# A change to a kernel

A Trainium2 kernel in raw Bass. Each change is traced through the code before it is run; then its result is given, and at the end why.

## The inputs

From the reference program:

~~~python
kernel_name = 'mk_conv_attn_hybrid_d2_conv_nchw128_f0c822'
~~~

The reference program's inputs, by name, type and shape:

~~~text
x: float32 [8, 128, 48, 48]
L0_conv_Wq: float32 [128, 128]
L0_conv_bq: float32 [128]
L0_conv_Wk: float32 [128, 128]
L0_conv_bk: float32 [128]
L0_conv_Wv: float32 [128, 128]
L0_conv_bv: float32 [128]
L0_conv_se_w1: float32 [8, 128]
L0_conv_se_w2: float32 [128, 8]
L0_conv_gamma: float32 [1]
L1_ffn_router_w: float32 [128, 8]
L1_ffn_router_b: float32 [8]
L1_ffn_expert_w: float32 [8, 128, 128]
L1_ffn_expert_b: float32 [8, 128]
~~~

## The kernel

This version passes the check below. Parts that the changes do not touch are left out, as marked.

~~~python
import concourse.bass as bass
from concourse import mybir
from contextlib import ExitStack
F32 = mybir.dt.float32
F32R = mybir.dt.float32r
ALU = mybir.AluOpType
ACT = mybir.ActivationFunctionType
AX = mybir.AxisListType
B, C, NTOK = 8, 128, 48 * 48
E, RED = 8, 8
TILE = 128
NT = NTOK // TILE
BW = 3 * TILE
NB = NTOK // BW
TPB = BW // TILE
LW = 2 * BW
TPS = LW // 128
LB = NTOK // LW
CHUNK = 512
QC = [(a, min(CHUNK, NTOK - a)) for a in range(0, NTOK, CHUNK)]
EC = [(0, CHUNK), (CHUNK, 3 * CHUNK), (4 * CHUNK, NTOK - 4 * CHUNK)]
GN_EPS, LN_EPS = 1e-5, 1e-5
SHIFT = C / 2.0
LAG = 2
LAG0 = 3
PTS = 6
RING0 = 6
ROW_BUFFER = {(0, 0): 1, (0, 1): 0, (1, 0): 3, (1, 1): 2, (2, 0): 4, (2, 1): 4}
def piece_of(j):
    return next(u for u, (a, w) in enumerate(EC) if a <= j * TILE < a + w)
EARLIER_BLOCK = {1: {8: [('uln',)], 10: [('uapply',)], 13: [('ut',)], 16: [('router',)]}, 2: {1: [('gates',)]},
                 3: {6: [('expert', 0)], 9: [('scaled', 0)], 12: [('expert', 1)], 13: [('scaled', 1)]},
                 4: {4: [('expert', 2)], 9: [('scaled', 2)]}}
BASE_TILES = {(1, 9): [0], (2, 6): [1], (3, 6): [2], (4, 6): [3], (5, 6): [4], (5, 14): [5]}
IMAGE = {(4, 17): [('stat', 0)], (5, 4): [('stat', 1)], (5, 10): [('stat', 2), ('stat', 3)], (5, 12): [('stat', 4)], (6,
# ... lines 36 to 38 left out
def values(b, n, j):
    of = {0: (n - 2, [NT - 2]), 1: (n - 2, [NT - 1]), 2: (n - 2, []), NT - 1: (n - 1, [j - LAG0, j - LAG0 + 1])}
    m, tiles = of.get(j, (n - 1, [j - LAG0]))
    if m < 0:
        return []
    return [("pv", b, m, t) for t in tiles] + ([("oevac", b, m)] if NT - 1 in tiles else [])
# ... lines 45 to 84 left out
def statistics(b):
    return [("stat", b, m) for m in range(NB)] + [("gn_mean", b), ("gn_dev", b), ("gn_var", b), ("gn_norm", b),
                                                  ("se_in", b), ("se_out", b)]
def moe(b, m, norm, ut, router, experts):
    s = {router: [("router", b, m)], router + 1: [("gates", b, m)]}
    if ut is not None:
        merge(s, {ut: [("ut", b, m)]})
    if norm is not None:
        merge(s, {norm: [("uln", b, m)], norm + 1: [("uapply", b, m)]})
    for i, slot in enumerate(experts):
        s.setdefault(slot, []).append((("expert", "scaled")[i % 2], b, m, i // 2))
    return s
MOE_SLOTS = [(6, 9, 11, [13, 13, 15, 16, 17, 18]), (22, 25, 26, [28, 28, 31, 31, 32, 33]), (31, 34, 35,
             [37, 38, 39, 40, 41, 42]), (39, 42, 43, [45, 45, 46, 46, 47, 47]), (44, 48, 49, [50, 51, 51, 52, 52, 54])]
O1_SLOTS = [20, 29, 38, 40]
LAST_O1_SLOTS = [20, 23, 38, 40, 48, 56]
LAST_MOE_SLOTS = [(6, 9, 11, [13, 13, 15, 16, 17, 18]), (21, 24, 25, [26, 26, 28, 29, 30, 31]), (27, 32, 33,
                  [34, 35, 36, 37, 37, 39]), (39, 41, 42, [43, 43, 44, 44, 45, 45]), (43, 46, 47,
                  [48, 48, 49, 49, 50, 50]), (48, 51, 52, [57, 57, 58, 60, 60, 62]), (56, 59, 61,
                  [63, 63, 64, 64, 65, 65])]
PROJECT_SLOTS = {0: [('xg', 0)], 2: [('xg', 1)], 4: [('xg', 2)], 10: [('qproj', 0), ('vproj', 0)], 12: [('vproj', 1)],
                 18: [('vproj', 2)], 19: [('vproj', 3), ('qproj', 1)], 20: [('vproj', 4), ('vproj', 5)]}
EARLY_SLOTS = [([12, 14, 15, 16, 17], 17, [20, 21, 23]), ([21, 21, 23, 23, 24], 25, [25, 26, 29]), ([25, 26, 27, 27, 30], 31,
               [32, 34, 37])]
def one_block(b, w):
    return b + 1 == B and w >= (LB - 1) * NT
def source(b, w):
    if TPS <= w < 2 * TPS:
        return w - TPS, 0
    if NT + 2 * TPS <= w < NT + 3 * TPS and b + 1 < B:
        return w - NT - 2 * TPS, 1
    return None
def mirrored(b, w):
    if NT <= w < NT + TPS:
        return w - NT, 0
    if 2 * NT + TPS <= w < 2 * NT + 2 * TPS and b + 1 < B:
        return w - 2 * NT - TPS, 1
    return None
def slot_kind(b, w):
    return "m1" if mirrored(b, w) else "s1"
def early(b):
    s = {}
    for r, (banks, top, exps) in enumerate(EARLY_SLOTS):
        for c, slot in enumerate(banks):
            merge(s, {slot: [("score", b, 0, r, c)]})
        merge(s, {top: [("row_max", b, 0, r)]})
        for u, slot in enumerate(exps):
            merge(s, {slot: [("exp", b, 0, r, u)]})
    return s
def merge(slots, more):
    for slot, steps in more.items():
        slots.setdefault(slot, []).extend(steps)
SOON = ("expert", "scaled", "vproj", "qproj", "score", "row_max", "gates")
FIRST_BLOCK = {0: [('fold', 0)], 1: [('fold', 1)], 4: [('fold', 2), ('foldsplit',)]}
def first_stage():
    s = statistics(0)[:9]
    s.insert(s.index(("gn_mean", 0)) + 1, ("fuse", 0))
    s += [("xgnorm", 0, 0), ("xg", 0, 0), ("xgnorm", 0, 1), ("qproj", 0, 0), ("vproj", 0, 0), ("xg", 0, 1), ("xgnorm", 0, 2),
          ("score", 0, 0, 0, 0), ("xg", 0, 2), ("score", 0, 0, 0, 1), ("score", 0, 0, 0, 2), ("score", 0, 0, 0, 3),
          ("score", 0, 0, 0, 4), ("row_max", 0, 0, 0), ("exp", 0, 0, 0, 0)]
    rest = {8: [("gn_norm", 0)], 10: [("se_in", 0)], 13: [("se_out", 0)], 14: [("spread", 0)]}
    merge(rest, {j: [("vproj", 0, m)] for j, m in {6: 1, 7: 2, 8: 3, 10: 4, 12: 5}.items()})
    return s + [step for j in range(len(QC), NT)
                for step in (attention0(0, 0, j) if j > len(QC) else []) + rest.get(j, [])]
# ... lines 149 to 157 left out
    for m, slot in enumerate(LAST_O1_SLOTS if b + 1 == B else O1_SLOTS):
# ... lines 159 to 189 left out
PLAN = first_stage() + [step for b in range(B) for step in batch(b)]
RAISES = {
# ... lines 192 to 209 left out
    "router": ["ring_full", "logit_max_ready"], "gates": ["gate_exp_ready", "gates_ready"],
    "expert": ["ring_full", "expert_added"], "scaled": ["ring_full", "terms_ready", "terms_paired", "tile_added"],
}
LAST = {"score": "score_ready", "s1": "p1_exp_ready", "o1evac": "o1_chan_ready", "o1half": "o1_chan_ready", "fold": "bias_left", "gn_dev": "gn_dev_ready", "gn_var": "gn_var_ready", "se_in": "se_hidden_ready", "se_out": "se_exp_ready",
        "fuse": "fused_ready", "vproj": "v_lo_ready", "rows": "base_rows_ready",
        "qproj": "q_lo_ready", "pt": "pt_lo_ready", "ot": "o_added", "tnt": "tnt_lo_ready", "o1t": "o1_added",
        "ut": "u_lo_ready", "router": "logit_max_ready", "expert": "expert_added", "scaled": "terms_ready"}
CHAINED = {"stat": 1, "gn_dev": 2, "se_out": 6, "rowsum": 3, "ot": 2, "ln": 6, "o1add": 5, "uln": 6, "router": 8, "gates": 3,
           "expert": 3, "lnapply": 2, "uapply": 2}
LAST_BLOCK, LAST_TILE = (B - 1, NB - 1), ("scaled", B - 1, NB - 1, TPB - 1)
def linked(step):
    return 4 if step == LAST_TILE else CHAINED.get(step[0], 0)
def count():
    order, links, total = {name: {} for names in RAISES.values() for name in names}, {}, 0
    for step in PLAN:
        for name in RAISES[step[0]]:
            order[name][step] = len(order[name]) + 1
        links[step] = total
        total += linked(step)
    return order, links
ORDER, LINKS = count()
RING = list(ORDER["ring_full"])
def ring_order(left):
    order = [0, 1, 2, 3, 4, RING0, RING0 + 1]
    turn = -left % len(order)
    return order[turn:] + order[:turn]
def ring_banks():
    free = [RING0, RING0 + 1, 0, 1, 2, 3, 4]
    had, bank, before = {}, {}, {}
    ring_index = {step: i for i, step in enumerate(RING)}
    ordered = -1
    for step in PLAN:
        kind, b = step[0], step[1]
# ... lines 243 to 256 left out
        if step in ORDER["ring_full"]:
# ... lines 258 to 262 left out
RING_BANK, BANK_BEFORE = ring_banks()
def build(nc, x, tokens, wqkv, channel, se, ew, eb, y):
    ctx = ExitStack()
    with ctx:
        def sb(name, shape, dt=F32):
            return ctx.enter_context(nc.sbuf_tensor(name, shape, dt))
        ps = ctx.enter_context(nc.psum_tensor("ps", [128, 8, 512], F32))
# ... lines 270 to 284 left out
        rw_pair = sb("rw_pair", [128, 2, E], F32R)
        ew_hi = sb("ew_hi", [128, E * 128], F32R)
        ew_lo = sb("ew_lo", [128, E * 128], F32R)
        x_chan = sb("x_chan", [128, NTOK])
        t_tok = sb("t_tok", [128, NT, 128])
        rows_src = sb("rows_src", [128, 2, 128])
# ... lines 291 to 310 left out
        acc = sb("acc", [128, 2, TPB, 128])
        o_chan = sb("o_chan", [128, BW])
        p_rows = row_space[:, 0:5 * NTOK].rearrange("p (s w) -> p s w", s=5)
        terms = p_rows[:, 2, LW:LW + 2 * 5 * 128].rearrange("p (s a w) -> p s a w", s=2, a=5)
        keep = sb("keep", [128, TPS - 1, LW])
# ... lines 316 to 322 left out
        FOLD = E * 128 + E
        fold_w = t_tok[:, 0:9, :].rearrange("p t w -> p (t w)")[:, 0:FOLD]
        fold_b = t_tok[:, 9:18, :].rearrange("p t w -> p (t w)")[:, 0:FOLD]
        ew_stage, rw_stage = fold_w[:, 0:E * 128], fold_w[:, E * 128:FOLD]
# ... lines 327 to 345 left out
        logits = sb("logits", [128, TPB, E])
# ... lines 347 to 353 left out
        gates = sb("gates", [128, 2, TPB, E])
        def signal(name):
            return ctx.enter_context(nc.semaphore(name))
        gn_stats_ready = signal("gn_stats_ready")
        ring_full = signal("ring_full")
# ... lines 359 to 364 left out
        xg_norm_ready = signal("xg_norm_ready")
        xg_hi_ready = signal("xg_hi_ready")
        xg_lo_ready = signal("xg_lo_ready")
        rows_spread = signal("rows_spread")
# ... lines 369 to 378 left out
        q_lo_ready = signal("q_lo_ready")
# ... lines 380 to 383 left out
        pt_lo_ready = signal("pt_lo_ready")
        pv_done = signal("pv_done")
        o_chan_ready = signal("o_chan_ready")
        o_added = signal("o_added")
# ... lines 388 to 400 left out
        o1_added = signal("o1_added")
# ... lines 402 to 405 left out
        u_lo_ready = signal("u_lo_ready")
        logit_max_ready = signal("logit_max_ready")
        gate_exp_ready = signal("gate_exp_ready")
        gates_ready = signal("gates_ready")
        expert_added = signal("expert_added")
        terms_ready = signal("terms_ready")
        terms_paired = signal("terms_paired")
        tile_added = signal("tile_added")
# ... lines 414 to 421 left out
        e_hi_ready = signal("e_hi_ready")
        e_split = signal("e_split")
        w_hi_ready = signal("w_hi_ready")
        w_lo_ready = signal("w_lo_ready")
        vector_chain = signal("vector_chain")
        y_stored = [signal(f"y_stored{i}") for i in range(2)]
        signals = {s.name: s for s in (score_ready, p1_exp_ready, o1_chan_ready, base_rows_ready, fused_ready, bias_left, expert_added, terms_ready, gn_dev_ready, gn_var_ready,
                                       logit_max_ready, o_added, o1_added, pt_lo_ready, q_lo_ready,
# ... lines 430 to 432 left out
        FOLD_PARTS = [(0, 512), (512, 1024), (1024, FOLD)]
        def at(sem, *step):
            return ORDER[sem.name][step]
        def ring_bank(step):
            return ps[:, RING_BANK[step], :]
        def row_part(n, r, a, w):
            if r == TPB - 1 and n % 2 and a >= EC[-1][0]:
                return row_space[:, 5 * NTOK + a - EC[-1][0]:5 * NTOK + a - EC[-1][0] + w]
            return p_rows[:, ROW_BUFFER[r, n % 2], a:a + w]
        def with_bias(step):
            return ring_bank(step)[:, 0:TPB * 130].rearrange("p (t w) -> p t w", w=130)
        def kept(t, which):
            if t < TPS - 1:
                return keep[:, t, :]
            return t_late[:, :, :].rearrange("p t w -> p (t w)") if which else p_rows[:, ROW_BUFFER[2, 0], 0:LW]
        def exponentials(b, w):
            return kept(*source(b, w)) if source(b, w) else p1_f[:, w % 2, :]
        def filled(step):
            return at(ring_full, *step)
        def chained(step, links):
            return LINKS[step] + links
        def term_of(b, m, k, i):
            if ("scaled", b, m, k) == LAST_TILE:
                return keep[:, 0, i * 128:(i + 1) * 128]
            if m == 4:
                slot = k if b + 1 == B else k % 2
                return x_chan[:, (slot * 5 + i) * 128:(slot * 5 + i + 1) * 128]
            return terms[:, (m + k) % 2, i, :]
        def residual(m, k):
            return t_tok[:, TPB * m + k, :] if m < 4 else t_late[:, TPB * (m - 4) + k, :]
        def tile_before(b, m, k, distance):
            if ("scaled", b, m, k) == LAST_TILE:
                return None
            if (b, m) == (B - 1, 4):
                distance = 3
            t = (b * NB + m) * TPB + k - distance
            return (t // (NB * TPB), t // TPB % NB, t % TPB) if t >= 0 else None
        def u_high(b, m):
            return q_hi[:, 0, :] if (b, m) == LAST_BLOCK else u_hi[:, :]
        def u_low(b, m):
            return q_lo[:, 0, :] if (b, m) == LAST_BLOCK else u_lo[:, :]
        def tiled(ap):
            return ap.rearrange("p (t w) -> p t w", w=128)
        @block.sync
        def _(sp):
            def load(b, u):
                cols = slice(u * LW, (u + 1) * LW)
                sp.dma_start(x_chan[:, cols], x[b][:, cols]).then_inc(x_loaded[u], 16)
# ... lines 481 to 483 left out
            load(0, 2)
            sp.dma_start(biases[:, 0:4], channel).then_inc(biases_loaded, 16)
            sp.dma_start(se_sb[:, :], se).then_inc(se_loaded, 16)
            sp.dma_start(fold_b, eb).then_inc(fold_loaded, 16)
            sp.dma_start(fold_w, ew).then_inc(fold_loaded, 16)
            def load_tokens(b, u):
                tiles = slice(0, 4 * TPB) if u == 0 else slice(4 * TPB, NT)
                sp.dma_start(t_tok[:, tiles, :], tokens[b][:, tiles, :]).then_inc(tokens_loaded[u], 16)
            sp.wait_ge(e_split, 2)
            load_tokens(0, 0)
            load_tokens(0, 1)
            def store(b, mb):
                sp.wait_ge(tile_added, at(tile_added, "scaled", b, mb, TPB - 1))
                sp.dma_start(y[b, mb], acc[:, mb % 2, :, :]).then_inc(y_stored[mb % 2], 16)
            for b in range(B):
                if b + 1 < B:
                    sp.wait_ge(xg_norm_ready, at(xg_norm_ready, "xgnorm", b, LB - 1))
                    if b:
                        sp.wait_ge(tile_added, at(tile_added, "scaled", b - 1, 4, TPB - 1))
                    for u in range(LB):
                        load(b + 1, u)
# ... lines 505 to 519 left out
        def _(pool):
# ... lines 521 to 538 left out
            def take(step):
                kind, b = step[0], step[1]
                if kind == "gn_var":
                    pool.wait_ge(gn_var_ready, at(gn_var_ready, *step))
                    pool.tensor_tensor(grstd, gve, minus_half[:, 0:1], ALU.pow).then_inc(gn_rstd_ready, 1)
                if kind == "baset":
                    m = step[2]
                    t = t_tok[:, TPB * m:TPB * (m + 1), :]
                    shape = [128, TPB, 128]
                    pool.wait_ge(base_rows_ready, at(base_rows_ready, "rows", b, 0))
                    pool.wait_ge(tokens_loaded[m // 4], 16 * (b + 1))
                    pool.tensor_tensor(t, t, base_rows[:, 0, :].unsqueeze(1).broadcast_to(shape), ALU.mult)\
                        .then_inc(base_scaled, 1)
                    pool.wait_ge(base_scaled, at(base_scaled, *step))
                    pool.tensor_tensor(t, t, base_rows[:, 1, :].unsqueeze(1).broadcast_to(shape), ALU.add)\
                        .then_inc(base_tok_ready, 1)
                if kind == "ln":
                    pool.wait_ge(ln_var_ready, at(ln_var_ready, *step))
                    pool.tensor_tensor(ln_rs[:, :], ln_ve[:, :], minus_half[:, :], ALU.pow).then_inc(ln_rstd_ready, 1)
                if kind == "scaled" and step != LAST_TILE:
                    m, k = step[2:]
                    term = [term_of(b, m, k, i) for i in range(5)]
                    total, paired = acc[:, m % 2, k, :], at(terms_paired, *step) * 4 - 4
                    pool.wait_ge(terms_ready, at(terms_ready, *step))
                    pool.tensor_tensor(term[0], term[0], term[1], ALU.add).then_inc(terms_paired, 1)
                    pool.tensor_tensor(term[2], term[2], term[3], ALU.add).then_inc(terms_paired, 1)
                    pool.wait_ge(expert_added, at(expert_added, "expert", b, m, k))
                    pool.tensor_tensor(total, total, term[4], ALU.add).then_inc(terms_paired, 1)
                    pool.wait_ge(terms_paired, paired + 2)
                    pool.tensor_tensor(term[0], term[0], term[2], ALU.add).then_inc(terms_paired, 1)
                    pool.wait_ge(terms_paired, paired + 4)
                    pool.tensor_tensor(total, total, term[0], ALU.add).then_inc(tile_added, 1)
                if kind == "uln":
                    pool.wait_ge(u_var_ready, at(u_var_ready, *step))
                    pool.tensor_tensor(u_rs[:, :], u_ve[:, :], minus_half[:, :], ALU.pow).then_inc(u_rstd_ready, 1)
# ... lines 574 to 576 left out
        def _(act):
# ... lines 578 to 582 left out
            def take(step):
# ... lines 584 to 603 left out
                elif kind == "vproj":
                    m = step[2]
                    act.wait_ge(ring_full, filled(step))
                    if m == 0 and b:
                        act.wait_ge(pv_done, at(pv_done, "pv", b - 1, NB - 1, NT - 1))
                    act.activation(v_hi[:, TPB * m:TPB * (m + 1), :], with_bias(step)[:, :, 0:128], ACT.Copy)\
                        .then_inc(v_hi_ready, 1)
                elif kind == "foldsplit":
                    act.wait_ge(bias_folded, 1)
                    act.activation(rw_pair[:, 0, :], rw_stage, ACT.Copy).then_inc(e_hi_ready, 1)
                    act.activation(ew_hi[:, :], ew_stage, ACT.Copy).then_inc(e_hi_ready, 1)
                elif kind == "qproj":
                    n = step[2]
                    if not b and not n:
                        act.wait_ge(fused_ready, 3)
                    act.wait_ge(ring_full, filled(step))
                    act.activation(q_hi[:, n % 2, :], ring_bank(step)[:, 0:BW], ACT.Identity,
                                   bias=biases[:, 5:6]).then_inc(q_hi_ready, 1)
# ... lines 622 to 693 left out
                elif kind == "o1evac":
                    ib = step[2]
                    act.wait_ge(pv1_done, at(pv1_done, "pv1", b, ib * NT + NT - 1))
                    if ib >= 2:
                        act.wait_ge(ring_full, filled(("o1t", b, 2 * (ib - 2) + 1)))
                    act.activation(o1_chan[ib % 2].rearrange("p (s w) -> p s w", s=2), ps[:, 4:6, 0:BW],
                                   ACT.Copy).then_inc(o1_chan_ready, 1)
                elif kind == "ut":
                    act.wait_ge(ring_full, filled(step))
                    act.activation(u_high(b, step[2]), ring_bank(step)[:, 0:BW], ACT.Identity,
                                   bias=plus_one[:, :]).then_inc(u_hi_ready, 1)
                elif kind == "gates":
                    act.wait_ge(logit_max_ready, at(logit_max_ready, "router", *step[1:]))
                    act.activation(gexp[:, :, :], centred[:, :, :], ACT.Exp).then_inc(gate_exp_ready, 1)
                elif kind == "scaled":
                    m, k = step[2:]
                    act.wait_ge(ring_full, filled(step))
                    if k == 0:
                        act.wait_ge(gates_ready, at(gates_ready, "gates", b, m))
                    earlier = tile_before(b, m, k, 2)
                    if earlier:
                        act.wait_ge(tile_added, at(tile_added, "scaled", *earlier))
                    for e in range(E // 2):
                        ins = act.activation(term_of(b, m, k, e), ring_bank(step)[:, e * 128:(e + 1) * 128],
                                             ACT.Identity, scale=gates[:, m % 2, k, E // 2 + e:E // 2 + e + 1])
                    ins.then_inc(terms_ready, 1)
            for step in PLAN:
                take(step)
        @block.vector
        def _(dve):
            dve.wait_ge(consts_made, 11)
            def take(step):
                kind, b = step[0], step[1]
                links = [0]
                def link(ins):
                    links[0] += 1
                    ins.then_inc(vector_chain, 1)
# ... lines 731 to 752 left out
                elif kind == "foldsplit":
# ... lines 754 to 756 left out
                    dve.wait_ge(e_hi_ready, 2)
                    dve.tensor_tensor(rw_pair[:, 1, :], rw_stage, rw_pair[:, 0, :], ALU.subtract).then_inc(e_split, 1)
                    dve.tensor_tensor(ew_lo[:, :], ew_stage, ew_hi[:, :], ALU.subtract).then_inc(e_split, 1)
                elif kind == "gn_dev":
                    dve.wait_ge(gn_stats_ready, at(gn_stats_ready, "gn_mean", b))
                    dve.wait_ge(ring_full, filled(step))
                    bank = ring_bank(step)[:, 0:1]
                    link(dve.tensor_copy(gmean, bank))
# ... lines 765 to 847 left out
                        dve.wait_ge(tile_added, at(tile_added, "scaled", b - 1, 3, TPB - 1))
# ... lines 849 to 952 left out
                elif kind == "o1add":
# ... lines 954 to 962 left out
                    for k in range(TPB):
# ... lines 964 to 966 left out
                        if k < TPB - 1:
                            link(ins)
                    ins.then_inc(o1_added, 1)
                elif kind == "ut":
                    dve.wait_ge(u_hi_ready, at(u_hi_ready, *step))
                    dve.scalar_tensor_tensor(out=u_low(b, step[2]), in0=ring_bank(step)[:, 0:BW], scalar=1.0,
                                             in1=u_high(b, step[2]), op0=ALU.add, op1=ALU.subtract).then_inc(u_lo_ready, 1)
                elif kind == "router":
                    m = step[2]
                    dve.wait_ge(ring_full, filled(step))
                    shape = [128, TPB, E]
                    link(dve.tensor_reduce(logits[:, :, :],
                                           ring_bank(step)[:, 0:TPB * 2 * E].rearrange("p (t h e) -> p t e h", h=2,
                                                                                       e=E), AX.X, ALU.add))
                    dve.wait_ge(vector_chain, chained(step, links[0]))
                    link(dve.tensor_reduce(lmax[:, :], logits[:, :, :], AX.X, ALU.max))
                    dve.wait_ge(vector_chain, chained(step, links[0]))
                    dve.tensor_tensor(centred[:, :, :], logits[:, :, :],
                                      lmax[:, :].unsqueeze(2).broadcast_to(shape),
                                      ALU.subtract).then_inc(logit_max_ready, 1)
                    own = logits[:, :, :].unsqueeze(3).broadcast_to([128, TPB, E, E])
                    other = logits[:, :, :].unsqueeze(2).broadcast_to([128, TPB, E, E])
# ... lines 989 to 1013 left out
                elif kind == "expert":
                    m, k = step[2:]
                    dve.wait_ge(ring_full, filled(step))
                    if k == 0:
                        dve.wait_ge(gates_ready, at(gates_ready, "gates", b, m))
                        if b or m >= 2:
                            dve.wait_ge(y_stored[m % 2], 16 * (b * (NB // 2) + m // 2))
                    earlier = tile_before(b, m, k, 2)
                    if earlier:
                        dve.wait_ge(tile_added, at(tile_added, "scaled", *earlier))
                    sums = acc[:, m % 2, k, :], term_of(b, m, k, 4)
                    for e in range(E // 2):
                        term = ring_bank(step)[:, e * 128:(e + 1) * 128]
                        gate = gates[:, m % 2, k, e:e + 1]
                        if e >= 2:
                            dve.wait_ge(vector_chain, chained(step, links[0] - 1))
                        if e == 1:
                            ins = dve.tensor_scalar(sums[1], term, gate, None, ALU.mult)
# ... lines 1032 to 1035 left out
                        if e < E // 2 - 1:
                            link(ins)
                    ins.then_inc(expert_added, 1)
                elif step == LAST_TILE:
                    m, k = step[2:]
                    term = [term_of(b, m, k, i) for i in range(5)]
                    total = acc[:, m % 2, k, :]
                    dve.wait_ge(expert_added, at(expert_added, "expert", b, m, k))
                    link(dve.tensor_tensor(total, total, term[4], ALU.add))
                    dve.wait_ge(terms_ready, at(terms_ready, *step))
                    link(dve.tensor_tensor(term[0], term[0], term[1], ALU.add))
                    link(dve.tensor_tensor(term[2], term[2], term[3], ALU.add))
                    dve.wait_ge(vector_chain, chained(step, links[0]))
                    link(dve.tensor_tensor(term[0], term[0], term[2], ALU.add))
                    dve.wait_ge(vector_chain, chained(step, links[0]))
                    dve.tensor_tensor(total, total, term[0], ALU.add).then_inc(tile_added, 1)
                assert links[0] == linked(step), (kind, links[0])
            for step in PLAN:
                take(step)
        @block.tensor
        def _(pe):
            pe.wait_ge(consts_made, 11)
            def three(out, lhs_hi, lhs_lo, rhs_hi, rhs_lo, start=True, stop=True):
                pe.matmul(out, lhs_hi, rhs_hi, start=start, stop=False)
                pe.matmul(out, lhs_hi, rhs_lo, start=False, stop=False)
                return pe.matmul(out, lhs_lo, rhs_hi, start=False, stop=stop)
            def wait_ring(step):
                for earlier in BANK_BEFORE[step]:
                    kind, *rest = earlier
                    pe.wait_ge(signals[LAST[kind]], at(signals[LAST[kind]], {"o1t": "o1add"}.get(kind, kind), *rest))
            def wait_slot(b, w):
                if mirrored(b, w):
                    pe.wait_ge(p1_lo_ready, at(p1_lo_ready, "p1low", b, w))
                else:
                    pe.wait_ge(p1_exp_ready, at(p1_exp_ready, "s1", b, w))
            def transpose3(step, src):
                wait_ring(step)
                for k in range(TPB):
                    ins = pe.transpose(ring_bank(step)[:, k * 128:(k + 1) * 128], src(k), ident[:, :])
                ins.then_inc(ring_full, 1)
            def project(out, m):
                cols = slice(m * BW, (m + 1) * BW)
                return three(out, fused_hi[:, :], fused_lo[:, :], xg_hi[:, cols], xg_lo[:, cols])
            def take(step):
# ... lines 1080 to 1225 left out
                elif kind == "ut":
                    pe.wait_ge(u_tok_ready, at(u_tok_ready, "uapply", b, step[2]))
                    transpose3(step, lambda k: u_tok[:, k, :])
                elif kind == "router":
                    m = step[2]
                    if not b and not m:
                        pe.wait_ge(e_split, 2)
                    pe.wait_ge(u_lo_ready, at(u_lo_ready, "ut", b, m))
                    wait_ring(step)
                    for k in range(TPB):
                        tile = slice(k * 128, (k + 1) * 128)
                        out = ring_bank(step)[:, k * 2 * E:(k + 1) * 2 * E]
                        pe.matmul(out, u_low(b, m)[:, tile], rw_pair[:, :, :], start=True, stop=False)
                        ins = pe.matmul(out, u_high(b, m)[:, tile], rw_pair[:, :, :], start=False, stop=True)
                    ins.then_inc(ring_full, 1)
                elif kind in ("expert", "scaled"):
                    m, k = step[2:]
                    half = kind == "scaled"
                    wait_ring(step)
                    tile = slice(k * 128, (k + 1) * 128)
                    cols = slice(half * 512, (half + 1) * 512)
                    out = ring_bank(step)
                    three(out, u_high(b, m)[:, tile], u_low(b, m)[:, tile], ew_hi[:, cols], ew_lo[:, cols]).then_inc(ring_full, 1)
            for step in PLAN:
                take(step)
_INS = ["x", "tokens", "wqkv", "channel", "se", "ew", "eb"]
def kernel(x, L0_conv_Wq, L0_conv_bq, L0_conv_Wk, L0_conv_bk, L0_conv_Wv, L0_conv_bv, L0_conv_se_w1, L0_conv_se_w2,
# ... lines 1253 to 1256 left out
    def rows(a):
        return np.broadcast_to(np.asarray(a, dtype=np.float32).reshape(1, -1), (C, np.asarray(a).size))
# ... lines 1259 to 1274 left out
    for name in _INS:
        arrays[name] = np.ascontiguousarray(laid[name])
        args.append(nc.dram_tensor(name, arrays[name].shape, F32, kind="ExternalInput").ap())
    out = nc.dram_tensor("y", (B, NB, TILE, BW), F32, kind="ExternalOutput").ap()
# ... lines 1279 to 1283 left out
~~~

## The check

Each version is built for the chip and then run in the instruction-level simulator with its race detector on. The run must end, and the outputs must be finite and agree with the reference within bounds. A version can fail by a data race, a semaphore race, a deadlock, NaN or inf, wrong values, a read of memory that it has not written, or a refusal by the build. The simulator fills memory that was never written with NaN and refuses most reads of bytes that still belong to an earlier tile. The race detector takes semaphore waits and drains, with what follows from them, as order. Queue order serves between TensorE's matmuls and transposes, except in the row-tile case below; on another engine it does not order a compute instruction's write after an earlier compute instruction's read, whatever the distance. It also counts as data races, when nothing orders them, two engines on one PSUM bank and 32-partition quadrant, reads included; two matmuls from different row tiles of one tiling mode into one bank and quadrant; and two Pool instructions in which different Q7 cores both read or both write the same 16 partitions, the cores being counted from each operand's start partition. A wait on an engine's compute instruction covers its earlier compute instructions. Most reads of SBUF or PSUM bytes last written under another tensor's name are refused, padding included.

## Change 1, to the kernel above

~~~diff
--- before.py
+++ after.py
@@ -28,7 +28,8 @@
 ROW_BUFFER = {(0, 0): 1, (0, 1): 0, (1, 0): 3, (1, 1): 2, (2, 0): 4, (2, 1): 4}
 def piece_of(j):
     return next(u for u, (a, w) in enumerate(EC) if a <= j * TILE < a + w)
-EARLIER_BLOCK = {1: {8: [('uln',)], 10: [('uapply',)], 13: [('ut',)], 16: [('router',)]}, 2: {1: [('gates',)]},
+EARLIER_BLOCK = {1: {8: [('uln',)], 10: [('uapply',)], 13: [('ut',)], 15: [('mix', 0)], 16: [('mix', 1)], 17: [('mix', 2), ('router',)]},
+                 2: {1: [('gates',)]},
                  3: {6: [('expert', 0)], 9: [('scaled', 0)], 12: [('expert', 1)], 13: [('scaled', 1)]},
                  4: {4: [('expert', 2)], 9: [('scaled', 2)]}}
 BASE_TILES = {(1, 9): [0], (2, 6): [1], (3, 6): [2], (4, 6): [3], (5, 6): [4], (5, 14): [5]}
@@ -85,8 +86,11 @@
 def statistics(b):
     return [("stat", b, m) for m in range(NB)] + [("gn_mean", b), ("gn_dev", b), ("gn_var", b), ("gn_norm", b),
                                                   ("se_in", b), ("se_out", b)]
-def moe(b, m, norm, ut, router, experts):
-    s = {router: [("router", b, m)], router + 1: [("gates", b, m)]}
+def moe(b, m, norm, ut, mixes, experts):
+    s = {}
+    for k, slot in enumerate(mixes):
+        s.setdefault(slot, []).append(("mix", b, m, k))
+    merge(s, {mixes[-1]: [("router", b, m)], mixes[-1] + 1: [("gates", b, m)]})
     if ut is not None:
         merge(s, {ut: [("ut", b, m)]})
     if norm is not None:
@@ -94,18 +98,20 @@
     for i, slot in enumerate(experts):
         s.setdefault(slot, []).append((("expert", "scaled")[i % 2], b, m, i // 2))
     return s
-MOE_SLOTS = [(6, 9, 11, [13, 13, 15, 16, 17, 18]), (22, 25, 26, [28, 28, 31, 31, 32, 33]), (31, 34, 35,
-             [37, 38, 39, 40, 41, 42]), (39, 42, 43, [45, 45, 46, 46, 47, 47]), (44, 48, 49, [50, 51, 51, 52, 52, 54])]
+MOE_SLOTS = [(6, 9, [10, 11, 11], [13, 13, 15, 16, 17, 18]), (22, 24, [25, 26, 26], [28, 28, 31, 31, 32, 33]),
+             (31, 34, [35, 35, 36], [38, 38, 39, 40, 41, 42]), (39, 42, [43, 43, 44], [46, 46, 47, 48, 49, 49]),
+             (44, 49, [50, 50, 51], [52, 53, 53, 54, 54, 55])]
 O1_SLOTS = [20, 29, 38, 40]
 LAST_O1_SLOTS = [20, 23, 38, 40, 48, 56]
-LAST_MOE_SLOTS = [(6, 9, 11, [13, 13, 15, 16, 17, 18]), (21, 24, 25, [26, 26, 28, 29, 30, 31]), (27, 32, 33,
-                  [34, 35, 36, 37, 37, 39]), (39, 41, 42, [43, 43, 44, 44, 45, 45]), (43, 46, 47,
-                  [48, 48, 49, 49, 50, 50]), (48, 51, 52, [57, 57, 58, 60, 60, 62]), (56, 59, 61,
-                  [63, 63, 64, 64, 65, 65])]
+LAST_MOE_SLOTS = [(6, 9, [10, 11, 11], [13, 13, 15, 16, 17, 18]), (21, 24, [25, 25, 26], [28, 28, 29, 30, 31, 31]),
+                  (27, 32, [33, 33, 34], [35, 36, 36, 37, 38, 39]), (39, 41, [42, 42, 43], [44, 44, 45, 45, 46, 46]),
+                  (43, 47, [48, 48, 49], [50, 50, 51, 51, 52, 52]), (49, 53, [54, 54, 55], [57, 57, 58, 60, 60, 62]),
+                  (56, 59, [60, 61, 61], [63, 63, 64, 64, 65, 65])]
 PROJECT_SLOTS = {0: [('xg', 0)], 2: [('xg', 1)], 4: [('xg', 2)], 10: [('qproj', 0), ('vproj', 0)], 12: [('vproj', 1)],
                  18: [('vproj', 2)], 19: [('vproj', 3), ('qproj', 1)], 20: [('vproj', 4), ('vproj', 5)]}
 EARLY_SLOTS = [([12, 14, 15, 16, 17], 17, [20, 21, 23]), ([21, 21, 23, 23, 24], 25, [25, 26, 29]), ([25, 26, 27, 27, 30], 31,
                [32, 34, 37])]
+GATED = 3
 def one_block(b, w):
     return b + 1 == B and w >= (LB - 1) * NT
 def source(b, w):
@@ -134,7 +140,7 @@
 def merge(slots, more):
     for slot, steps in more.items():
         slots.setdefault(slot, []).extend(steps)
-SOON = ("expert", "scaled", "vproj", "qproj", "score", "row_max", "gates")
+SOON = ("mix", "router", "expert", "scaled", "vproj", "qproj", "score", "row_max", "gates")
 FIRST_BLOCK = {0: [('fold', 0)], 1: [('fold', 1)], 4: [('fold', 2), ('foldsplit',)]}
 def first_stage():
     s = statistics(0)[:9]
@@ -207,18 +213,18 @@
     "o1half": ["o1_chan_ready"],
     "o1t": ["ring_full"], "o1add": ["o1_added"], "uln": ["u_var_ready", "u_rstd_ready"], "uapply": ["u_tok_ready"],
     "ut": ["ring_full", "u_hi_ready", "u_lo_ready"],
-    "router": ["ring_full", "logit_max_ready"], "gates": ["gate_exp_ready", "gates_ready"],
+    "mix": ["ring_full", "logits_ready", "mix_terms_ready"], "router": ["logit_max_ready"], "gates": ["gate_exp_ready", "gates_ready"],
     "expert": ["ring_full", "expert_added"], "scaled": ["ring_full", "terms_ready", "terms_paired", "tile_added"],
 }
 LAST = {"score": "score_ready", "s1": "p1_exp_ready", "o1evac": "o1_chan_ready", "o1half": "o1_chan_ready", "fold": "bias_left", "gn_dev": "gn_dev_ready", "gn_var": "gn_var_ready", "se_in": "se_hidden_ready", "se_out": "se_exp_ready",
         "fuse": "fused_ready", "vproj": "v_lo_ready", "rows": "base_rows_ready",
         "qproj": "q_lo_ready", "pt": "pt_lo_ready", "ot": "o_added", "tnt": "tnt_lo_ready", "o1t": "o1_added",
-        "ut": "u_lo_ready", "router": "logit_max_ready", "expert": "expert_added", "scaled": "terms_ready"}
-CHAINED = {"stat": 1, "gn_dev": 2, "se_out": 6, "rowsum": 3, "ot": 2, "ln": 6, "o1add": 5, "uln": 6, "router": 8, "gates": 3,
-           "expert": 3, "lnapply": 2, "uapply": 2}
+        "ut": "u_lo_ready", "mix": "mix_terms_ready", "expert": "expert_added", "scaled": "terms_ready"}
+CHAINED = {"stat": 1, "gn_dev": 2, "se_out": 6, "rowsum": 3, "ot": 2, "ln": 6, "o1add": 5, "uln": 6, "router": 7, "gates": 3,
+           "expert": 2, "lnapply": 2, "uapply": 2}
 LAST_BLOCK, LAST_TILE = (B - 1, NB - 1), ("scaled", B - 1, NB - 1, TPB - 1)
 def linked(step):
-    return 4 if step == LAST_TILE else CHAINED.get(step[0], 0)
+    return 5 if step == LAST_TILE else CHAINED.get(step[0], 0)
 def count():
     order, links, total = {name: {} for names in RAISES.values() for name in names}, {}, 0
     for step in PLAN:
@@ -282,12 +288,13 @@
         biases = sb("biases", [128, 8])
         se_sb = sb("se_sb", [128, RED + 128])
         w1_sb, w2_sb = se_sb[:, 0:RED], se_sb[0:RED, RED:RED + 128]
-        rw_pair = sb("rw_pair", [128, 2, E], F32R)
-        ew_hi = sb("ew_hi", [128, E * 128], F32R)
-        ew_lo = sb("ew_lo", [128, E * 128], F32R)
+        FOLD = E * 128 + E
+        ew_hi = sb("ew_hi", [128, FOLD], F32R)
+        ew_lo = sb("ew_lo", [128, FOLD], F32R)
         x_chan = sb("x_chan", [128, NTOK])
         t_tok = sb("t_tok", [128, NT, 128])
-        rows_src = sb("rows_src", [128, 2, 128])
+        rows_src = x_chan[:, 0:256].rearrange("p (a w) -> p a w", a=2)
+        mix_last = sb("mix_last", [128, 256])
         base_rows = sb("base_rows", [128, 2, 128])
         t_late = sb("t_late", [128, 2 * TPB, 128])
         xg_hi = sb("xg_hi", [128, NTOK], F32R)
@@ -311,7 +318,7 @@
         acc = sb("acc", [128, 2, TPB, 128])
         o_chan = sb("o_chan", [128, BW])
         p_rows = row_space[:, 0:5 * NTOK].rearrange("p (s w) -> p s w", s=5)
-        terms = p_rows[:, 2, LW:LW + 2 * 5 * 128].rearrange("p (s a w) -> p s a w", s=2, a=5)
+        terms = p_rows[:, 2, LW:LW + 1024].rearrange("p (s w) -> p s w", s=2)
         keep = sb("keep", [128, TPS - 1, LW])
         ones = t_late[:, 0, :]
         p1_f = p_rows[:, 0, 0:2 * LW].rearrange("p (s w) -> p s w", s=2)
@@ -320,10 +327,8 @@
         p1_hi = pt_hi[:, :, :].rearrange("p (s a) w -> p s (a w)", a=2)
         p1_lo = pt_lo[:, :, :].rearrange("p (s a) w -> p s (a w)", a=2)
         w_stage = p_rows[:, 0, 0:384].rearrange("p (a w) -> p a w", a=3)
-        FOLD = E * 128 + E
         fold_w = t_tok[:, 0:9, :].rearrange("p t w -> p (t w)")[:, 0:FOLD]
         fold_b = t_tok[:, 9:18, :].rearrange("p t w -> p (t w)")[:, 0:FOLD]
-        ew_stage, rw_stage = fold_w[:, 0:E * 128], fold_w[:, E * 128:FOLD]
         wait_carrier = sb("wait_carrier", [128, 1])
         gn_raw = sb("gn_raw", [128, NB, 6])
         gn_mv = sb("gn_mv", [128, 2])
@@ -404,6 +409,8 @@
         u_tok_ready = signal("u_tok_ready")
         u_hi_ready = signal("u_hi_ready")
         u_lo_ready = signal("u_lo_ready")
+        mix_terms_ready = signal("mix_terms_ready")
+        logits_ready = signal("logits_ready")
         logit_max_ready = signal("logit_max_ready")
         gate_exp_ready = signal("gate_exp_ready")
         gates_ready = signal("gates_ready")
@@ -426,7 +433,7 @@
         vector_chain = signal("vector_chain")
         y_stored = [signal(f"y_stored{i}") for i in range(2)]
         signals = {s.name: s for s in (score_ready, p1_exp_ready, o1_chan_ready, base_rows_ready, fused_ready, bias_left, expert_added, terms_ready, gn_dev_ready, gn_var_ready,
-                                       logit_max_ready, o_added, o1_added, pt_lo_ready, q_lo_ready,
+                                       mix_terms_ready, o_added, o1_added, pt_lo_ready, q_lo_ready,
                                        se_exp_ready, se_hidden_ready, tnt_lo_ready, u_lo_ready,
                                        v_lo_ready)}
         block = ctx.enter_context(nc.Block())
@@ -452,12 +459,26 @@
         def chained(step, links):
             return LINKS[step] + links
         def term_of(b, m, k, i):
+            return terms_of(b, m, k)[:, i * 128:(i + 1) * 128]
+        def terms_of(b, m, k):
             if ("scaled", b, m, k) == LAST_TILE:
-                return keep[:, 0, i * 128:(i + 1) * 128]
+                return keep[:, 0, 0:512]
             if m == 4:
                 slot = k if b + 1 == B else k % 2
-                return x_chan[:, (slot * 5 + i) * 128:(slot * 5 + i + 1) * 128]
-            return terms[:, (m + k) % 2, i, :]
+                return x_chan[:, slot * 512:(slot + 1) * 512]
+            return terms[:, (m + k) % 2, :]
+        def mix_pair(m, k):
+            if m == 4:
+                return x_chan[:, 2 * LW + k * 256:2 * LW + (k + 1) * 256]
+            return mix_last[:, :] if k == TPB - 1 else p_rows[:, 2, LW + 1024 + k * 256:LW + 1280 + k * 256]
+        def mix_term(m, k, i):
+            return mix_pair(m, k)[:, i * 128:(i + 1) * 128]
+        def mix_block_before(b, m):
+            if m == 4:
+                return (b - 1, 4) if b else None
+            if m == 0:
+                return (b - 1, 5) if b else None
+            return (b, 3 if m == 5 else m - 1)
         def residual(m, k):
             return t_tok[:, TPB * m + k, :] if m < 4 else t_late[:, TPB * (m - 4) + k, :]
         def tile_before(b, m, k, distance):
@@ -489,7 +510,7 @@
             def load_tokens(b, u):
                 tiles = slice(0, 4 * TPB) if u == 0 else slice(4 * TPB, NT)
                 sp.dma_start(t_tok[:, tiles, :], tokens[b][:, tiles, :]).then_inc(tokens_loaded[u], 16)
-            sp.wait_ge(e_split, 2)
+            sp.wait_ge(e_split, 1)
             load_tokens(0, 0)
             load_tokens(0, 1)
             def store(b, mb):
@@ -497,7 +518,7 @@
                 sp.dma_start(y[b, mb], acc[:, mb % 2, :, :]).then_inc(y_stored[mb % 2], 16)
             for b in range(B):
                 if b + 1 < B:
-                    sp.wait_ge(xg_norm_ready, at(xg_norm_ready, "xgnorm", b, LB - 1))
+                    sp.wait_ge(ring_full, filled(("rows", b, 0)))
                     if b:
                         sp.wait_ge(tile_added, at(tile_added, "scaled", b - 1, 4, TPB - 1))
                     for u in range(LB):
@@ -557,17 +578,22 @@
                     pool.tensor_tensor(ln_rs[:, :], ln_ve[:, :], minus_half[:, :], ALU.pow).then_inc(ln_rstd_ready, 1)
                 if kind == "scaled" and step != LAST_TILE:
                     m, k = step[2:]
-                    term = [term_of(b, m, k, i) for i in range(5)]
+                    term, mixed = terms_of(b, m, k), mix_pair(m, k)
                     total, paired = acc[:, m % 2, k, :], at(terms_paired, *step) * 4 - 4
+                    gate = gates[:, m % 2, k, 2 * GATED:E].unsqueeze(2).broadcast_to([128, 2, 128])
+                    pool.wait_ge(gates_ready, at(gates_ready, "gates", b, m))
+                    pool.wait_ge(mix_terms_ready, at(mix_terms_ready, "mix", b, m, k))
+                    pool.tensor_tensor(tiled(mixed), tiled(mixed), gate, ALU.mult).then_inc(terms_paired, 1)
                     pool.wait_ge(terms_ready, at(terms_ready, *step))
-                    pool.tensor_tensor(term[0], term[0], term[1], ALU.add).then_inc(terms_paired, 1)
-                    pool.tensor_tensor(term[2], term[2], term[3], ALU.add).then_inc(terms_paired, 1)
+                    pool.wait_ge(terms_paired, paired + 1)
+                    pool.tensor_tensor(term[:, 0:256], term[:, 0:256], mixed, ALU.add).then_inc(terms_paired, 1)
                     pool.wait_ge(expert_added, at(expert_added, "expert", b, m, k))
-                    pool.tensor_tensor(total, total, term[4], ALU.add).then_inc(terms_paired, 1)
                     pool.wait_ge(terms_paired, paired + 2)
-                    pool.tensor_tensor(term[0], term[0], term[2], ALU.add).then_inc(terms_paired, 1)
+                    pool.tensor_tensor(term[:, 0:256], term[:, 0:256], term[:, 256:512], ALU.add).then_inc(terms_paired, 1)
+                    pool.wait_ge(terms_paired, paired + 3)
+                    pool.tensor_tensor(term[:, 0:128], term[:, 0:128], term[:, 128:256], ALU.add).then_inc(terms_paired, 1)
                     pool.wait_ge(terms_paired, paired + 4)
-                    pool.tensor_tensor(total, total, term[0], ALU.add).then_inc(tile_added, 1)
+                    pool.tensor_tensor(total, total, term[:, 0:128], ALU.add).then_inc(tile_added, 1)
                 if kind == "uln":
                     pool.wait_ge(u_var_ready, at(u_var_ready, *step))
                     pool.tensor_tensor(u_rs[:, :], u_ve[:, :], minus_half[:, :], ALU.pow).then_inc(u_rstd_ready, 1)
@@ -610,8 +636,7 @@
                         .then_inc(v_hi_ready, 1)
                 elif kind == "foldsplit":
                     act.wait_ge(bias_folded, 1)
-                    act.activation(rw_pair[:, 0, :], rw_stage, ACT.Copy).then_inc(e_hi_ready, 1)
-                    act.activation(ew_hi[:, :], ew_stage, ACT.Copy).then_inc(e_hi_ready, 1)
+                    act.activation(ew_hi[:, :], fold_w, ACT.Copy).then_inc(e_hi_ready, 1)
                 elif kind == "qproj":
                     n = step[2]
                     if not b and not n:
@@ -702,6 +727,15 @@
                     act.wait_ge(ring_full, filled(step))
                     act.activation(u_high(b, step[2]), ring_bank(step)[:, 0:BW], ACT.Identity,
                                    bias=plus_one[:, :]).then_inc(u_hi_ready, 1)
+                elif kind == "mix":
+                    m, k = step[2:]
+                    act.wait_ge(ring_full, filled(step))
+                    if k == 0 and at(gates_ready, "gates", b, m) > 1:
+                        act.wait_ge(gates_ready, at(gates_ready, "gates", b, m) - 1)
+                    act.activation(logits[:, k, :], ring_bank(step)[:, 256:256 + E], ACT.Copy).then_inc(logits_ready, 1)
+                    if mix_block_before(b, m):
+                        act.wait_ge(tile_added, at(tile_added, "scaled", *mix_block_before(b, m), k))
+                    act.activation(mix_pair(m, k), ring_bank(step)[:, 0:256], ACT.Copy).then_inc(mix_terms_ready, 1)
                 elif kind == "gates":
                     act.wait_ge(logit_max_ready, at(logit_max_ready, "router", *step[1:]))
                     act.activation(gexp[:, :, :], centred[:, :, :], ACT.Exp).then_inc(gate_exp_ready, 1)
@@ -713,9 +747,9 @@
                     earlier = tile_before(b, m, k, 2)
                     if earlier:
                         act.wait_ge(tile_added, at(tile_added, "scaled", *earlier))
-                    for e in range(E // 2):
+                    for e in range(GATED):
                         ins = act.activation(term_of(b, m, k, e), ring_bank(step)[:, e * 128:(e + 1) * 128],
-                                             ACT.Identity, scale=gates[:, m % 2, k, E // 2 + e:E // 2 + e + 1])
+                                             ACT.Identity, scale=gates[:, m % 2, k, GATED + e:GATED + e + 1])
                     ins.then_inc(terms_ready, 1)
             for step in PLAN:
                 take(step)
@@ -754,9 +788,8 @@
                     dve.wait_ge(bias_left, len(FOLD_PARTS))
                     dve.scalar_tensor_tensor(out=fold_w, in0=fold_b, scalar=1.0 / C, in1=fold_w, op0=ALU.mult,
                                              op1=ALU.add).then_inc(bias_folded, 1)
-                    dve.wait_ge(e_hi_ready, 2)
-                    dve.tensor_tensor(rw_pair[:, 1, :], rw_stage, rw_pair[:, 0, :], ALU.subtract).then_inc(e_split, 1)
-                    dve.tensor_tensor(ew_lo[:, :], ew_stage, ew_hi[:, :], ALU.subtract).then_inc(e_split, 1)
+                    dve.wait_ge(e_hi_ready, 1)
+                    dve.tensor_tensor(ew_lo[:, :], fold_w, ew_hi[:, :], ALU.subtract).then_inc(e_split, 1)
                 elif kind == "gn_dev":
                     dve.wait_ge(gn_stats_ready, at(gn_stats_ready, "gn_mean", b))
                     dve.wait_ge(ring_full, filled(step))
@@ -973,12 +1006,8 @@
                                              in1=u_high(b, step[2]), op0=ALU.add, op1=ALU.subtract).then_inc(u_lo_ready, 1)
                 elif kind == "router":
                     m = step[2]
-                    dve.wait_ge(ring_full, filled(step))
                     shape = [128, TPB, E]
-                    link(dve.tensor_reduce(logits[:, :, :],
-                                           ring_bank(step)[:, 0:TPB * 2 * E].rearrange("p (t h e) -> p t e h", h=2,
-                                                                                       e=E), AX.X, ALU.add))
-                    dve.wait_ge(vector_chain, chained(step, links[0]))
+                    dve.wait_ge(logits_ready, at(logits_ready, "mix", b, m, TPB - 1))
                     link(dve.tensor_reduce(lmax[:, :], logits[:, :, :], AX.X, ALU.max))
                     dve.wait_ge(vector_chain, chained(step, links[0]))
                     dve.tensor_tensor(centred[:, :, :], logits[:, :, :],
@@ -1021,8 +1050,8 @@
                     earlier = tile_before(b, m, k, 2)
                     if earlier:
                         dve.wait_ge(tile_added, at(tile_added, "scaled", *earlier))
-                    sums = acc[:, m % 2, k, :], term_of(b, m, k, 4)
-                    for e in range(E // 2):
+                    sums = acc[:, m % 2, k, :], term_of(b, m, k, GATED)
+                    for e in range(GATED):
                         term = ring_bank(step)[:, e * 128:(e + 1) * 128]
                         gate = gates[:, m % 2, k, e:e + 1]
                         if e >= 2:
@@ -1033,20 +1062,24 @@
                             ins = dve.scalar_tensor_tensor(out=sums[e % 2], in0=term, scalar=gate,
                                                            in1=sums[e % 2] if e else residual(m, k),
                                                            op0=ALU.mult, op1=ALU.add)
-                        if e < E // 2 - 1:
+                        if e < GATED - 1:
                             link(ins)
                     ins.then_inc(expert_added, 1)
                 elif step == LAST_TILE:
                     m, k = step[2:]
-                    term = [term_of(b, m, k, i) for i in range(5)]
+                    term = [term_of(b, m, k, i) for i in range(GATED + 1)]
                     total = acc[:, m % 2, k, :]
                     dve.wait_ge(expert_added, at(expert_added, "expert", b, m, k))
-                    link(dve.tensor_tensor(total, total, term[4], ALU.add))
+                    link(dve.tensor_tensor(total, total, term[GATED], ALU.add))
+                    dve.wait_ge(mix_terms_ready, at(mix_terms_ready, "mix", b, m, k))
                     dve.wait_ge(terms_ready, at(terms_ready, *step))
+                    for i in range(2):
+                        link(dve.scalar_tensor_tensor(out=term[i], in0=mix_term(m, k, i), scalar=gates[:, m % 2, k, 6 + i:7 + i],
+                                                      in1=term[i], op0=ALU.mult, op1=ALU.add))
+                    dve.wait_ge(vector_chain, chained(step, links[0] - 2))
+                    link(dve.tensor_tensor(total, total, term[2], ALU.add))
+                    dve.wait_ge(vector_chain, chained(step, links[0] - 1))
                     link(dve.tensor_tensor(term[0], term[0], term[1], ALU.add))
-                    link(dve.tensor_tensor(term[2], term[2], term[3], ALU.add))
-                    dve.wait_ge(vector_chain, chained(step, links[0]))
-                    link(dve.tensor_tensor(term[0], term[0], term[2], ALU.add))
                     dve.wait_ge(vector_chain, chained(step, links[0]))
                     dve.tensor_tensor(total, total, term[0], ALU.add).then_inc(tile_added, 1)
                 assert links[0] == linked(step), (kind, links[0])
@@ -1226,26 +1259,24 @@
                 elif kind == "ut":
                     pe.wait_ge(u_tok_ready, at(u_tok_ready, "uapply", b, step[2]))
                     transpose3(step, lambda k: u_tok[:, k, :])
-                elif kind == "router":
-                    m = step[2]
+                elif kind == "mix":
+                    m, k = step[2:]
                     if not b and not m:
-                        pe.wait_ge(e_split, 2)
+                        pe.wait_ge(e_split, 1)
                     pe.wait_ge(u_lo_ready, at(u_lo_ready, "ut", b, m))
                     wait_ring(step)
-                    for k in range(TPB):
-                        tile = slice(k * 128, (k + 1) * 128)
-                        out = ring_bank(step)[:, k * 2 * E:(k + 1) * 2 * E]
-                        pe.matmul(out, u_low(b, m)[:, tile], rw_pair[:, :, :], start=True, stop=False)
-                        ins = pe.matmul(out, u_high(b, m)[:, tile], rw_pair[:, :, :], start=False, stop=True)
-                    ins.then_inc(ring_full, 1)
+                    tile = slice(k * 128, (k + 1) * 128)
+                    cols = slice(2 * GATED * 128, FOLD)
+                    three(ring_bank(step)[:, 0:256 + E], u_high(b, m)[:, tile], u_low(b, m)[:, tile], ew_hi[:, cols],
+                          ew_lo[:, cols]).then_inc(ring_full, 1)
                 elif kind in ("expert", "scaled"):
                     m, k = step[2:]
-                    half = kind == "scaled"
                     wait_ring(step)
                     tile = slice(k * 128, (k + 1) * 128)
-                    cols = slice(half * 512, (half + 1) * 512)
-                    out = ring_bank(step)
-                    three(out, u_high(b, m)[:, tile], u_low(b, m)[:, tile], ew_hi[:, cols], ew_lo[:, cols]).then_inc(ring_full, 1)
+                    a = GATED * 128 if kind == "scaled" else 0
+                    cols = slice(a, a + GATED * 128)
+                    three(ring_bank(step)[:, 0:GATED * 128], u_high(b, m)[:, tile], u_low(b, m)[:, tile], ew_hi[:, cols],
+                          ew_lo[:, cols]).then_inc(ring_full, 1)
             for step in PLAN:
                 take(step)
 _INS = ["x", "tokens", "wqkv", "channel", "se", "ew", "eb"]
~~~

### Trace

1. The diff, hunk by hunk.
- `EARLIER_BLOCK`, `moe`, `MOE_SLOTS`, `LAST_MOE_SLOTS`, `SOON`: each router step gets three `mix` steps before it, and slots move.
- `RAISES`, `LAST`, `CHAINED`, `linked`: `mix` raises `ring_full`, `logits_ready` and `mix_terms_ready`. Router links go 8 to 7, expert 3 to 2, last tile 4 to 5.
- SBUF: `rw_pair` goes, `ew_hi`/`ew_lo` become FOLD = 1032 wide, `rows_src` becomes `x_chan[:, 0:256]`, and `mix_last` is new. `terms` shrinks to 2 x 512.
- `terms_of`, `mix_pair`, `mix_block_before`: new addresses in `x_chan` and `p_rows[:, 2]`.
- SP: `e_split` wait 2 to 1; the x load waits on `ring_full` of `rows`.
- Pool `scaled`, ACT `foldsplit`/`mix`/`scaled`, DVE `foldsplit`/`router`/`expert`/last tile, PE `mix`/`expert`/`scaled`: rewritten.

2. Space and extents. `rw_pair` (16 words) is replaced by 8 + 8 words; `rows_src` (256) by `mix_last` (256). Growth is zero. `terms` covers 768..1792 of row 2; mix k=0 covers 1792..2048 and k=1 2048..2304 = NTOK. In `x_chan`, terms cover at most 3*512 = 1536 = 2*LW, and the mixes 1536..2304. Nothing overlaps or runs out. `fold_w` is 1032 of 1152 words.

3. Columns. `expert` takes 0..384, `scaled` 384..768 and `mix` 768..1032, which is experts 6 and 7 plus 8 logits. Gates are e = 0..2 on DVE, `GATED + e` = 3..5 on ACT, and 6, 7 on Pool or in the last tile. Each expert enters once. The outputs are 384 and 264 fp32 words, within one bank's 512, as the Trainium skill's PSUM page requires. The logits keep hi*hi + hi*lo + lo*hi.

4. Fold split. ACT raises `e_hi_ready` once and DVE waits 1; DVE raises `e_split` once and SP and PE wait 1. SP may overwrite `t_tok` only after the DVE read, which itself waited for the ACT read. Printed waits agree.

5. Which m does each slot list serve? If `EARLIER_BLOCK` were m=5, its terms would lie in row 2 during attention rows with odd n. The first MoE entry (6, 9, ...) precedes the first O1 slot 20, and the last list has seven entries for six O1 slots. So the early group is (b-1,4), the first list entry (b-1,5), then m=0 and up. This matches `mix_block_before`: 4 follows (b-1,4), 5 follows (b,3), 0 follows (b-1,5).

6. Lifetime of m=4 mixes in `x_chan`. They are written at (1,15)..(1,17) of batch b and last read by Pool at (4,9). SP loads x of b+1 only after `tile_added` of `"scaled", b - 1, 4, TPB - 1`. The first image statistics come at (4,17). No load lands between. The last batch's (7,4) mixes come after all loads, and wait for the (6,4) tiles.

7. `rows_src` in `x_chan[:, 0:256]`. Can terms overwrite it before PE reads? BASE tile 0 needs `base_rows` at (1,9), while the first m=4 terms come at (3,6). ACT and DVE wait for a `ring_full` count above that of `rows`. The load waits `filled(("rows", b, 0))`. For b=0, `spread` stands at j=14, after `xgnorm` 0..2 and all `vproj`, so that wait follows the x reads. For later blocks the `spread` and `xgnorm` positions, and the writer, are in left-out parts (IMAGE tail, batch, take); no printed line contradicts the order.

8. Row 2 mixes. (b-1,5) at slot 10 writes after the PE transposes of the odd rows, since ACT waits a later `ring_full`. Before the next odd rows, the printed DVE wait for `b - 1, 3, TPB - 1` remains; its exact guard is left out. It already protected 768..2048, and the new tail is later in the same row.

9. Mix reuse waits. List 3 of the ordinary batch mixes at 43, 43, 44 and needs the previous tiles scaled at 38, 40, 42. List 4 mixes at 50, 50, 51 with tiles at 47, 49 or earlier. The last batch's m=5 mixes at 60, 61, 61 need (7,3), finished by 52. All producers are earlier in PLAN, so ACT does not wait on its own future.

10. Operand u. Slot 49 now holds `ut` with expert and scaled k=2 of the block before. Would `u_hi` be overwritten first? Slot 42 already has this shape in both versions, with `scaled` beside `ut`; `expert` and `scaled` are in `SOON`, `ut` is not. The sort itself is left out. In the last batch, earlier experts end before 32, 41, 47 and 53, and m=5 uses `q_hi`/`q_lo`.

11. Logits. ACT overwrites `logits` after the preceding `gates_ready`, which DVE raises after its router reads. The removed chain wait also covered `lmax` and `centred`. The new `logits_ready` wait reaches back through ACT's gate wait and its earlier Exp, so both are free. Logits and mix copies both read the bank on ACT, and `mix_terms_ready` comes last, so bank reuse covers both.

12. Gates have a new reader, Pool. Is a DVE rewrite two blocks later ordered? `expert` (m+1,1) waits for tile (m,2), and DVE reaches it before gates(m+2). For (7,5), gates at 62 follow expert (7,4,2) at 60, which waits at distance 3 for (7,3,2). Closed. The ordinary sequence 3, 4, 5, 0 alternates parity likewise.

13. Pool chain. Base = 4*(index-1). The multiply gives base+1, waited before the mixed add; base+2 before folding 256..512; base+3 before folding 128..256; base+4 before the total. `terms_ready` and `expert_added` precede the reads of ACT's and DVE's terms. All operands start at one partition, so each Q7 core keeps its own; waits sit between dependents. No operand is in PSUM.

14. DVE chains. Expert has links at e=0, 1, and e=2 waits link 1: total 2. The last tile has links total, term0, term1, total+term2, term0+term1: total 5. The waits are 1, 3, 5 and cover each read. `term[3]` comes from expert's e=1, covered by `expert_added`. Router drops one link: 7.

15. Weighing. No deadlock, width or count fault was found. The riskiest new access is `rows_src` inside `x_chan`, closed on the printed side by the load's wait on `rows` and by the `ring_full` waits of the m=4 terms; its writer's position for b >= 1 is unseen. The forecast is a pass, with a data race there as the leading alternative.

Verdict before the run: it passes the check (chance of passing: 77 in 100).

### Result

The version passed the check.

## Why change 1 passed

A near version failed with a data race:

~~~text
RaceCondition: Single-core race (core 0)
WRITE(x_chan) without proper synchronization with prior op READ(x_chan) which is PE instruction #159, but this WRITE is only synchronized with PE instructions through #149. The current op is SDMA packets on HWDGE queue of SP (qSPDynamicHW) engines 0,1,2,3,4,5,6,7,8,9,10,11,12,13,14,15 (#10 on engine 0).
Prior Instruction I-21308 :  PE Matmult wait:S[rows_spread]>=1 out=[dt.float32@ps_set+3072:[[4096, 128], [1, 128]]] in=[dt.float32@ident_set:[[128, 128], [1, 128]], dt.float32@x_chan_set:[[2304, 128], [1, 128]]] start_tensor_calc=True stop_tensor_calc=True is_transpose=True tile_size=(128, 128) tile_position=(0, 0) 
[cut]
~~~

From that version to this one (the hunks that bear on the fault; 6 others are left out):

~~~diff
--- before.py
+++ after.py
@@ -519,5 +519,5 @@
             for b in range(B):
                 if b + 1 < B:
-                    sp.wait_ge(xg_norm_ready, at(xg_norm_ready, "xgnorm", b, LB - 1))
+                    sp.wait_ge(ring_full, filled(("rows", b, 0)))
                     if b:
                         sp.wait_ge(tile_added, at(tile_added, "scaled", b - 1, 4, TPB - 1))
~~~

The easiest place to break was `rows_src`, which this change turns into `x_chan[:, 0:256]`. The next image load writes `x_chan[:, 0:768]` first, so it must come after the PE transposes that read `rows_src`. `sp.wait_ge(ring_full, filled(("rows", b, 0)))` keeps that order: the PE raises that count at the end of the `rows` step.

The near version kept `sp.wait_ge(xg_norm_ready, at(xg_norm_ready, "xgnorm", b, LB - 1))`. That wait covers readers of the image only. In `first_stage` all three `xgnorm` steps stand before `("spread", 0)`, so it can pass before the rows are read.

The message names exactly this: an SP DMA write to `x_chan` against a PE transpose that waits on `rows_spread`. The write is ordered after PE #149, and the read is #159. In the original kernel `rows_src` was a tensor of its own, so the old wait was enough there.

The deciding rule comes from the message and the code: a DMA write over bytes that compute instructions read needs a wait or an explicit drain that covers those reads. The six other differing hunks are not printed here. The message names only the `x_chan` write and the `rows_spread` transpose, which the printed hunk orders.

On a chip. No chip run of this version is shown, and a pass in the simulator leaves that open.

The trace in hindsight. The forecast was right. Step 7 decided it: it names `rows_src` in `x_chan` and closes it with the load's wait on `rows`.

Step 9 is false in "with tiles at 47, 49 or earlier". The list `[46, 46, 47, 48, 49, 49]` puts the scaled steps at 46, 48 and 49, and 47 is an expert step. Mixes at 50, 50 and 51 still follow them.

Steps 6, 7, 8 and 10 rested partly on left-out lines: the later batches' `spread` and `xgnorm` places, the row 2 guard, and the sort by `SOON`. The pass settles these doubts for the simulator's check only.

To carry over. When a small tensor is folded into a buffer that a DMA refills, check that the refill waits for the last reader of the folded bytes, and not only for the buffer's former readers.
